# A change to a kernel

A Trainium2 kernel in raw Bass. Each change is traced through the code before it is run; then its result is given, and at the end why.

## The inputs

From the reference program:

~~~python
kernel_name = 'mk_macaron_d1_jaxref_r4_a535d3'
~~~

The reference program's inputs, by name, type and shape:

~~~text
L0_attn_x: float32 [1, 4096, 256]
L0_attn_WQ: float32 [16, 16, 256]
L0_attn_WK: float32 [16, 16, 256]
L0_attn_WV: float32 [16, 16, 256]
L0_attn_WO: float32 [16, 256, 16]
L0_ffn_W_exp: float32 [256, 1024]
L0_ffn_b_exp: float32 [1024]
L0_ffn_up_weights: float32 [10, 512, 2, 2]
L0_ffn_up_bias: float32 [1024]
L0_ffn_down_weights: float32 [10, 512, 2, 2]
L0_ffn_W_con: float32 [1024, 256]
L0_ffn_b_con: float32 [256]
L0_ffn_down_bias: float32 [256]
~~~

## The kernel

This version passes the check below. Parts that the changes do not touch are left out, as marked.

~~~python
import concourse.bass as bass
from concourse import mybir
from contextlib import ExitStack
f32 = mybir.dt.float32
bf16 = mybir.dt.bfloat16
ALU = mybir.AluOpType
ACT = mybir.ActivationFunctionType
AX = mybir.AxisListType
S, D, H, DH = 4096, 256, 16, 16
HID, STAGES = 1024, 10
P = 128
TILE = 512
NT = S // TILE
NB = S // P
BT = TILE // P
DK = D // P
HB = HID // P
INNER = 7
DV = DH + 1
PARTS = 3
GROUPS = 6
SC = GROUPS * DH
SM = SC + PARTS
EPS = 1e-5
CH = [(j, c) for j in range(NT - 1, -1, -1) for c in range(j, -1, -1)]
# ... lines 26 to 31 stand in the diff
Q32 = 32
def w_offset(s):
    return 32 * (2 ** s - 1)
W_LEN = w_offset(INNER)
INNER_DMAS = sum(min(HB, P // 2 ** (s + 1)) for s in range(INNER))
def program(nc, x, w_exp_t, up_w, up_b, down_w, w_con, b_con, down_b, wq, wk, wv, wo, out):
    ctx = ExitStack()
    with ctx:
        def sb(name, shape, dt=f32):
            return ctx.enter_context(nc.sbuf_tensor(name, shape, dt))
        def sem(name):
            return ctx.enter_context(nc.semaphore(name))
        X = sb("X", [P, NB, D])
        OA = sb("OA", [P, NB, D])
        V = sb("V", [P, NB, H, DV])
        QK = sb("QK", [P, 4 * S // 2])
        PG = sb("PG", [P, HB, TILE])
        PB = [[PG[:, 4 * i + 2 * k:4 * i + 2 * k + 2, :] for k in range(2)] for i in range(2)]
        SEL = sb("SEL", [P, Q32])
        VH = sb("VH", [P, NB, DV])
        MU = sb("MU", [P, DK, HID])
        MD = sb("MD", [P, HB, D])
        WQ, WK, WV, WO = (sb(n, [P, DK, D]) for n in ("WQ", "WK", "WV", "WO"))
        XN = sb("XN", [P, BT, D])
        XT = sb("XT", [P, DK, TILE])
# ... lines 57 to 62 stand in the diff
        ident = sb("ident", [P, P])
        identb = sb("identb", [P, P], bf16)
        beta = sb("beta", [P, INNER])
# ... lines 66 to 69 left out
        GB = sb("GB", [P, HB])
        OB = sb("OB", [P, D])
        OB2 = REST[0][:, 0:D]
        BNS = sb("BNS", [P, NB, 6])
        LN = sb("LN", [P, 4, NB])
        MEAN = sb("MEAN", [P, NB])
        RSTD = sb("RSTD", [P, NB])
        MXP = sb("MXP", [P, NB, NT])
        NEGM = sb("NEGM", [P, 3, NB // 2])
        MP = sb("MP", [P, 2, PARTS, NB // 2], bf16)
        MROW = [sb(f"MROW{i}", [PARTS * NB // 2, P], bf16) for i in range(2)]
        RC = sb("RC", [P, BT])
# ... lines 82 to 89 stand in the diff
        g_ = G[:, :, :].rearrange("p a b -> p (a b)")
        def fold_scratch(t):
            o = W_LEN
# ... lines 93 to 104 left out
        scratch = {n: nc.dram_tensor(f"{n}_parts", [PARTS, H * DH, S], bf16).ap() for n in "qk"}
# ... lines 106 to 109 left out
        a_up, a_down = sem("a_up"), sem("a_down")
        fold_ps, fold_ev, mix_a, mix_v, mu_ps, mu_ev = (
            sem(n) for n in ("fold_ps", "fold_ev", "mix_a", "mix_v", "mu_ps", "mu_ev"))
        at_ps, at_ev, md_ps, md_ev, gb_rdy, ob_rdy = (
# ... lines 114 to 119 stand in the diff
        parts_out = [sem(f"parts_out{i}") for i in range(2)]
        v_ps, v_ev = sem("v_ps"), sem("v_ev")
        att_init = sem("att_init")
        ld_cur = [sem(f"ld_cur{t}") for t in range(NT)]
        ld_nxt = [sem(f"ld_nxt{t}") for t in range(NT)]
# ... lines 125 to 128 left out
        pv_done = sem("pv_done")
        vh_rdy, mx_ps, mx_red, m_step, m_rdy, mt_ps, mt_ev = (
            sem(n) for n in ("vh_rdy", "mx_ps", "mx_red", "m_step", "m_rdy", "mt_ps", "mt_ev"))
        ot_ev, os_ps, os_ev, ot_ps = sem("ot_ev"), sem("os_ps"), sem("os_ev"), sem("ot_ps")
# ... lines 133 to 138 stand in the diff
            return bass.ds(t * BT, BT) if not isinstance(t, int) else slice(t * BT, (t + 1) * BT)
        def block_at(t, b):
            return bass.ds(t * BT + b, 1) if not isinstance(t, int) else slice(t * BT + b, t * BT + b + 1)
        def inner_product(eng, F, link):
            cur = F["a"][1]
            for s in range(INNER):
# ... lines 145 to 148 left out
                xa, xb = F["xa"][:, 0:HB * n], F["xb"][:, 0:HB * n]
# ... lines 150 to 187 left out
        def _(sp):
# ... lines 189 to 215 left out
                inner_weights(down_w, FD["w"], s, in_down)
            for i in range(2):
                sp.dma_start(WC[i].rearrange("p (b d) -> p b d", d=D),
# ... lines 219 to 232 stand in the diff
                def part(name, p0, n, rep):
                    s = scratch[name][p0:p0 + n, hs, ts]
                    return s.to_broadcast([rep, DH, TILE]) if rep > 1 else s
                for dst, name, r0, p0, n, rep in (
# ... lines 237 to 243 stand in the diff
                c0 = (1 - g) * (S // 2)
# ... lines 245 to 257 stand in the diff
                    sp.wait_ge(st_ps[1], h * NCH + LAST[j] + 1)
                    sp.sem_inc(passed[3], 1)
                    load_slice(CK, CQ, h + 1, j, ld_cur[j])
# ... lines 261 to 266 left out
                    if j == 3:
                        load_m(2 * h + 2, 0)
            with sp.Fori(0, H - 2) as h:
# ... lines 270 to 279 stand in the diff
        @block.gpsimd
        def _(pool):
            seq = [0]
# ... lines 283 to 300 left out
            pool.sem_inc(a_down, 1)
            pool.sem_inc(parts_done, FREE_REST)
            def add_bias(t, n):
                pool.wait_ge(xn_rdy, n + 1)
# ... lines 305 to 317 stand in the diff
                                            ALU.subtract).then_inc(parts_done, 1)
            def copy_v(h, j, done):
                pool.wait_ge(pv_done, done + FREE_PB)
                pool.sem_inc(passed[0], 1)
# ... lines 322 to 343 left out
            for j in range(NT - 1, 0, -1):
                nc.gpsimd.tensor_copy(VH[:, j * BT:(j + 1) * BT, :],
                                      V[:, j * BT:(j + 1) * BT, 0, :]).then_inc(vh_rdy, 1)
            with pool.Fori(0, H - 1) as h:
# ... lines 348 to 354 stand in the diff
            act.sem_inc(v_ev, FREE_V)
            for b in range(HB):
                act.wait_ge(fold_ps, b + 1)
                nc.scalar.activation(T0[:, b, :], bank(b, BW), ACT.Copy).then_inc(fold_ev, 1)
# ... lines 359 to 373 left out
            for i in range(2):
                act.wait_ge(at_ps, i + 1)
                nc.scalar.activation(AT[:, i * 512:(i + 1) * 512], bank(4 + i), ACT.Copy).then_inc(at_ev, 1)
            for i in range(4):
# ... lines 378 to 408 stand in the diff
                j, c = CH[n]
                act.wait_ge(pv_done, h * NCH + n + 1)
                for half in range(2):
# ... lines 412 to 428 left out
                        take_sums(h, j)
            with act.Fori(0, H - 1) as h:
# ... lines 431 to 444 stand in the diff
            def link(ins):
                seq[0] += 1
                ins.then_inc(dve_seq, 1)
                dve.wait_ge(dve_seq, seq[0])
# ... lines 449 to 457 left out
            for s in range(INNER):
                v = ident[:, :].rearrange("p (h b l) -> p h b l", b=2, l=2 ** s)[:, :, 1, :]
                last = nc.vector.tensor_reduce(beta[:, s:s + 1], v, AX.XY, ALU.add)
# ... lines 461 to 466 left out
            def stats(t, b):
                nc.vector.bn_stats(BNS[:, block_at(t, b), :].rearrange("p o s -> p (o s)"),
                                   X[:, block_at(t, b), :].rearrange("p o d -> p (o d)")).then_inc(bns_done, 1)
            for t in range(NT):
# ... lines 471 to 494 stand in the diff
                        dve.wait_ge(mix_v, HB * (k + 3 * down))
                    dve.wait_ge(mix_a, HB * 3 * down + i + 1)
                    nc.vector.scalar_tensor_tensor(mix_dst(down, k, b), mix_src(down, k, ib), wb,
                                                   TT[:, b, 0:D if down else BW], ALU.mult, ALU.add
# ... lines 499 to 503 left out
            nc.vector.tensor_tensor(GB[:, :], T1[:, :, D], UB[:, :], ALU.add).then_inc(gb_rdy, 1)
            dve.wait_ge(in_bias, 32)
            link(nc.vector.tensor_tensor(OB[:, :], OB[:, :], OB2[:, :], ALU.add))
            nc.vector.tensor_scalar(OB[:, :], OB[:, :], 0.5, None, ALU.mult).then_inc(ob_rdy, 1)
# ... lines 508 to 580 stand in the diff
                r = [NEGM[:, k, :] for k in range(3)]
                mp = [MP[:, grp, k, :] for k in range(PARTS)]
# ... lines 583 to 589 stand in the diff
                step(nc.vector.tensor_tensor(r[1], r[0], mp[0], ALU.subtract), 3)
                step(nc.vector.tensor_copy(mp[1], r[1]), 4)
                step(nc.vector.tensor_tensor(r[2], r[1], mp[1], ALU.subtract), 5)
                nc.vector.tensor_copy(mp[2], r[2]).then_inc(m_rdy, 1)
            def take_rows(i, grp):
                dve.wait_ge(mt_ps, i + 1)
                nc.vector.tensor_copy(MROW[grp][:, :], PS[0:PARTS * NB // 2, 7 * 512 + 256:7 * 512 + 256 + P // 2].bitcast(bf16)
                                      ).then_inc(mt_ev, 1)
# ... lines 598 to 601 left out
            def take_o(h, j):
# ... lines 603 to 606 left out
                nc.vector.reciprocal(RC[:, :], O[:, :, DH]).then_inc(o_rc, 1)
                dve.wait_ge(o_rc, q + 1)
# ... lines 609 to 636 stand in the diff
                            take_rows(2 * h + 2, 0)
                    if s == TB_AT:
                        take_rows(2 * h + 1, 1)
                if more:
                    split_maxima(h + 1, 1)
# ... lines 642 to 654 stand in the diff
            pe.sem_inc(y_ps, 1)
            pe.sem_inc(pv_done, FREE_PB)
            pe.sem_inc(os_ps, 1)
# ... lines 658 to 664 left out
            for i in range(4):
                for k in range(4):
                    last = nc.tensor.transpose(PS[:, i * 512 + k * P:i * 512 + (k + 1) * P],
# ... lines 668 to 670 left out
            for i in range(2):
                for k in range(4):
                    b = 4 * i + k
                    last = nc.tensor.transpose(PS[:, (4 + i) * 512 + k * P:(4 + i) * 512 + (k + 1) * P],
# ... lines 675 to 678 left out
            for i in range(4):
                for k in range(2):
                    b = 2 * i + k
# ... lines 682 to 746 stand in the diff
            def scores(h, n, half):
                j, c = CH[n]
                if half == 0 and j == NT - 1:
                    pe.wait_ge(ld_cur[c], h * SLICE + SLICE)
# ... lines 751 to 784 left out
            def add_tiles(h, j, more):
# ... lines 786 to 792 left out
                for b in range(BT):
                    last = mm(PS[b * Q32:(b + 1) * Q32, 7 * 512:7 * 512 + P], SEL[:, :], OTS[:, b * P:(b + 1) * P],
                              start=True, stop=True, skip_group_check=True)
                last.then_inc(os_ps, 1)
            def turn_sums(h, j):
# ... lines 798 to 811 stand in the diff
                pe.wait_ge(m_rdy, i + 1)
                pe.sem_inc(passed[2], 1)
                nc.tensor.transpose(PS[0:PARTS * NB // 2, 7 * 512 + 256:7 * 512 + 256 + P // 2].bitcast(bf16),
                                    MP[:, grp, :, :].rearrange("p a b -> p (a b)"), identb[:, :]).then_inc(mt_ps, 1)
            def turn(h, more):
                for s in range(LAG, NCH + LAG):
                    hs, n = slot(h, s)
# ... lines 819 to 852 stand in the diff
            scores(0, 1, 1)
            values(0, 0, 0)
            values(0, 0, 1)
# ... lines 856 to 869 stand in the diff
    import concourse.bacc as bacc
    from concourse.bass_utils import run_bass_kernel_spmd
# ... lines 872 to 894 left out
~~~

## The check

Each version is built for the chip and then run in the instruction-level simulator with its race detector on. The run must end, and the outputs must be finite and agree with the reference within bounds. A version can fail by a data race, a semaphore race, a deadlock, NaN or inf, wrong values, a read of memory that it has not written, or a refusal by the build. The simulator fills memory that was never written with NaN and refuses most reads of bytes that still belong to an earlier tile.

## Change 1, to the kernel above

~~~diff
--- before.py
+++ after.py
@@ -26,6 +26,9 @@
 NCH = len(CH)
 LAST = {j: max(n for n, (a, _) in enumerate(CH) if a == j) for j in range(NT)}
 NMX = NCH * BT
+MX0 = [[(CH.index((j, c)), qs) for c in range(j, -1, -1) for qs in range(BT)] for j in range(NT)]
+MX0_START = [sum(len(m) for m in MX0[:j]) for j in range(NT)]
+MX0_FIRST = BT * BT
 SLICE = 6 * 16
 LAG = 2
 TB_AT, TA_AT = 4, 30
@@ -57,6 +60,7 @@
         G = PG
         SP3 = [sb(f"SP{i}", [P, PARTS, TILE], bf16) for i in range(2)]
         REST = [sb(f"REST{i}", [P, TILE]) for i in range(2)]
+        XN2A, XT2A = (OA[:, 4 * i:4 * i + 4, :] for i in range(2))
         OTS = XT[:, 0, :]
         OS = XN[:, 0, 0:P]
         MASK = sb("MASK", [P, TILE + 3 * P], bf16)
@@ -82,8 +86,20 @@
         PS = ctx.enter_context(nc.psum_tensor("PS", [P, 8 * 512], f32))
         def bank(b, n=512):
             return PS[:, b * 512:b * 512 + n]
+        def y_bank(b):
+            return bank(6 + b % 2, D)
+        TURNS = [("h", t * HB + b) if b < HB else ("qk", (t - 1) * 4 + b - HB)
+                 for t in range(NT + 1) for b in range(HB + 4) if (t < NT or b >= HB) and (t or b < HB)]
+        def turn_bank(kind, i):
+            return 2 + TURNS.index((kind, i)) % 3
+        def before_in_bank(kind, i):
+            n = TURNS.index((kind, i))
+            return TURNS[n - 3] if n >= 3 else None
         def qk(i):
             return QK[:, i * (S // 2):(i + 1) * (S // 2)].bitcast(bf16)
+        XN2B = QK[:, 0:BT * D].rearrange("p (b d) -> p b d", b=BT)
+        XT2B = QK[:, BT * D:2 * BT * D].rearrange("p (k t) -> p k t", k=DK)
+        XT2A = XT2A.rearrange("p a b -> p (a b)").rearrange("p (k t) -> p k t", k=DK)
         CK, CQ, NK, NQ = (qk(i) for i in range(4))
         oa = OA[:, :, :].rearrange("p a b -> p (a b)")
         vv = V[:, :, :, :].rearrange("p a b c -> p (a b c)")
@@ -114,6 +130,7 @@
             sem(n) for n in ("at_ps", "at_ev", "md_ps", "md_ev", "gb_rdy", "ob_rdy"))
         bns_done, ln_step, var_rdy, std_rdy = sem("bns_done"), sem("ln_step"), sem("var_rdy"), sem("std_rdy")
         xn_rdy, tr_ps, xt_rdy, xb_rdy = sem("xn_rdy"), sem("tr_ps"), sem("xt_rdy"), sem("xb_rdy")
+        or_rdy = sem("or_rdy")
         h_ps, gelu_done, y_ps, y_ev = sem("h_ps"), sem("gelu_done"), sem("y_ps"), sem("y_ev")
         qk_ps, hi_done, rest_done, mid_done, parts_done = (
             sem(n) for n in ("qk_ps", "hi_done", "rest_done", "mid_done", "parts_done"))
@@ -133,6 +150,23 @@
         o_rc, o_ev, out_done = sem("o_rc"), sem("o_ev"), sem("out_done")
         passed = [sem(f"passed_{e}") for e in ("pool", "dve", "pe", "sp")]
         FREE_Y, FREE_H, FREE_QK, FREE_REST, FREE_V, FREE_MX, FREE_O, FREE_PB = 2, 4, 4, 2, 2, 2, 1, 2
+        def seq_f(t):
+            return 2 * t - 1 if t else 0
+        def seq_p(t):
+            return 2 * t + 2 if t < NT - 1 else 2 * NT - 1
+        def seq_w(t):
+            return 2 * NT + 2 * t
+        def seq_f2(t):
+            return 2 * NT + 2 * t + 1
+        def y_w(t):
+            return NT + 2 * t - 1
+        def y_f2(t):
+            return NT + 2 * t + 2
+        Y_W0, Y_LAST = NT, 3 * NT - 1
+        def mx0_beside(t):
+            late = [(t - 2, i) for i in range(MX0_FIRST, len(MX0[t - 2]))] if t >= 2 else []
+            soon = [(t - 1, i) for i in range(min(MX0_FIRST, len(MX0[t - 1])))] if 1 <= t < NT else []
+            return late, soon
         x_v = x.rearrange("(t b p) d -> t p b d", p=P, b=BT)
         out_v = out.rearrange("(t b p) d -> t p b d", p=P, b=BT)
         def tile_blocks(t):
@@ -219,14 +253,6 @@
                              w_con[i * 512:(i + 1) * 512, :].rearrange("(b p) d -> p b d", p=P)).then_inc(in_wc, 16)
             for d, w in ((WQ, wq), (WK, wk), (WV, wv), (WO, wo)):
                 sp.dma_start(d[:, :, :], w.rearrange("(k p) n -> p k n", p=P)).then_inc(in_proj, 16)
-            with sp.Fori(0, NT) as t:
-                for w in range(4):
-                    sp.wait_ge(parts_done, t * 4 + w + 1 + FREE_REST)
-                    dst = scratch["q" if w < 2 else "k"][:, (w % 2) * P:(w % 2 + 1) * P, bass.ds(t * TILE, TILE)]
-                    sp.dma_start(dst.rearrange("a p t -> p a t"), SP3[w % 2][:, :, :]).then_inc(parts_out[w % 2], 16)
-            for i in range(2):
-                sp.wait_ge(parts_out[i], 16 * (2 * NT + 1))
-            sp.wait_ge(att_init, 2)
             def load_slice(kt, qt, h, j, sig):
                 ts = slice(j * TILE, (j + 1) * TILE)
                 hs = bass.ds(h * DH, DH) if not isinstance(h, int) else slice(h * DH, (h + 1) * DH)
@@ -237,7 +263,17 @@
                         (kt, "k", 0, 0, 3, 1), (kt, "k", 3, 0, 2, 1), (kt, "k", 5, 0, 1, 1),
                         (qt, "q", 0, 0, 1, 3), (qt, "q", 3, 1, 1, 2), (qt, "q", 5, 2, 1, 1)):
                     g = max(n, rep)
-                    sp.dma_start(dst[r0 * DH:(r0 + g) * DH, ts], part(name, p0, n, rep)).then_inc(sig, 16)
+                    if dst is not None:
+                        sp.dma_start(dst[r0 * DH:(r0 + g) * DH, ts], part(name, p0, n, rep)).then_inc(sig, 16)
+            for t in range(NT):
+                for w in range(4):
+                    sp.wait_ge(parts_done, t * 4 + w + 1 + FREE_REST)
+                    dst = scratch["q" if w < 2 else "k"][:, (w % 2) * P:(w % 2 + 1) * P, t * TILE:(t + 1) * TILE]
+                    sp.dma_start(dst.rearrange("a p t -> p a t"), SP3[w % 2][:, :, :]).then_inc(parts_out[w % 2], 16)
+                for i in range(2):
+                    sp.wait_ge(parts_out[i], 16 * (2 * t + 3))
+                load_slice(NK, NQ, 0, t, ld_nxt[t])
+                load_slice(CK, CQ, 0, t, ld_cur[t])
             def load_m(i, g):
                 sp.wait_ge(mt_ev, i + 1)
                 half = NB // 2
@@ -245,13 +281,13 @@
                 for p in range(PARTS):
                     sp.dma_start(CQ[SC + p:SC + p + 1, c0:c0 + S // 2], MROW[g][p * half:(p + 1) * half, :]
                                  ).then_inc(m_ld[g], 16)
-            for j in range(NT - 1, -1, -1):
-                load_slice(NK, NQ, 0, j, ld_nxt[j])
-            for j in range(NT - 1, -1, -1):
-                load_slice(CK, CQ, 0, j, ld_cur[j])
-            for j in range(NT - 1, -1, -1):
-                sp.wait_ge(mx_ps, BT * LAST[j] + BT)
-                load_slice(NK, NQ, 1, j, ld_nxt[j])
+            sp.wait_ge(mx_ps, MX0_START[NT - 1])
+            for j in range(NT - 1):
+                load_slice(None, NQ, 1, j, ld_nxt[j])
+            for c in range(NT - 1, -1, -1):
+                sp.wait_ge(mx_ps, MX0_START[NT - 1] + BT * (NT - c))
+                load_slice(NK, None, 1, c, ld_nxt[c])
+            load_slice(None, NQ, 1, NT - 1, ld_nxt[NT - 1])
             load_m(0, 0)
             def head_loads(h, more):
                 for j in range(NT - 1, -1, -1):
@@ -270,10 +306,13 @@
                 head_loads(h, True)
             head_loads(H - 2, False)
             load_m(2 * H - 1, 1)
-            with sp.Fori(0, NT) as t:
-                sp.wait_ge(y_ev, (t + 2 * NT) * BT + BT + FREE_Y)
+            with sp.Fori(0, NT - 1) as t:
+                sp.wait_ge(y_ev, y_f2(t) * BT + BT + FREE_Y)
                 sp.dma_start(out.rearrange("(b p) d -> p b d", p=P)[:, bass.ds(t * BT, BT), :],
                              X[:, bass.ds(t * BT, BT), :]).then_inc(out_done, 16)
+            sp.wait_ge(y_ev, 3 * NT * BT + FREE_Y)
+            sp.dma_start(out.rearrange("(b p) d -> p b d", p=P)[:, NB - BT:NB, :], X[:, NB - BT:NB, :]
+                         ).then_inc(out_done, 16)
             sp.wait_ge(out_done, 16 * NT)
             for g in range(2):
                 sp.wait_ge(m_ld[g], 48 * H)
@@ -305,13 +344,12 @@
                 nc.gpsimd.tensor_tensor(X[:, tile_blocks(t), :], X[:, tile_blocks(t), :],
                                         OB[:, :].unsqueeze(1).to_broadcast([P, BT, D]), ALU.add).then_inc(xb_rdy, 1)
             pool.wait_ge(ob_rdy, 1)
-            with pool.Fori(0, NT) as t:
-                add_bias(t, t)
-            with pool.Fori(0, NT) as t:
-                for w in range(4):
-                    u = t * 4 + w
+            for t in range(NT + 1):
+                if t < NT:
+                    add_bias(t, seq_f(t))
+                for u in range((t - 1) * 4, t * 4) if t else ():
+                    w = u % 4
                     pool.wait_ge(rest_done, u + 1 + FREE_QK)
-                    pool.sem_inc(passed[0], 1)
                     nc.gpsimd.tensor_copy(SP3[w % 2][:, 1, :], REST[w % 2][:, :]).then_inc(mid_done, 1)
                     pool.wait_ge(mid_done, u + 1)
                     nc.gpsimd.tensor_tensor(SP3[w % 2][:, 2, :], REST[w % 2][:, :], SP3[w % 2][:, 1, :],
@@ -348,7 +386,7 @@
                 head_masks(h, True)
             head_masks(H - 1, False)
             with pool.Fori(0, NT) as t:
-                add_bias(t, t + 3 * NT)
+                add_bias(t, t + 2 * NT)
         @block.scalar
         def _(act):
             act.sem_inc(gelu_done, FREE_H)
@@ -378,31 +416,36 @@
                 act.wait_ge(md_ps, i + 1)
                 nc.scalar.activation(MD[:, 2 * i:2 * i + 2, :].rearrange("p a b -> p (a b)"), bank(4 + i), ACT.Copy,
                                      scale=0.5).then_inc(md_ev, 1)
-            def std(k):
+            def std(k, cols):
                 act.wait_ge(var_rdy, k + 1)
-                nc.scalar.activation(LN[:, 3, :], LN[:, 2, :], ACT.Sqrt).then_inc(std_rdy, 1)
+                nc.scalar.activation(LN[:, 3, cols], LN[:, 2, cols], ACT.Sqrt).then_inc(std_rdy, 1)
             def gelus(n, y):
                 act.wait_ge(y_ps, y * BT + 1)
                 for b in range(HB):
                     act.wait_ge(h_ps, n * HB + b + 1)
-                    nc.scalar.activation(G[:, b, :], bank(2 + b % 4), ACT.Gelu, bias=GB[:, b:b + 1]
+                    src = bank(turn_bank("h", n * HB + b) if isinstance(n, int) and n < NT else 2 + b % 4)
+                    nc.scalar.activation(G[:, b, :], src, ACT.Gelu, bias=GB[:, b:b + 1]
                                          ).then_inc(gelu_done, 1)
-            std(0)
+            std(0, slice(0, NB))
             act.wait_ge(gb_rdy, 1)
             act.wait_ge(md_ev, 4)
-            with act.Fori(0, NT) as t:
-                gelus(t, t)
-            std(1)
-            with act.Fori(0, NT) as t:
+            def project(t):
                 for w in range(4):
                     act.wait_ge(parts_out[w % 2], (t * 2 + w // 2) * 16 + 16)
                     act.wait_ge(qk_ps, t * 4 + w + 1)
-                    nc.scalar.activation(SP3[w % 2][:, 0, :], bank(2 + w), ACT.Copy).then_inc(hi_done, 1)
+                    nc.scalar.activation(SP3[w % 2][:, 0, :], bank(turn_bank("qk", t * 4 + w)), ACT.Copy).then_inc(hi_done, 1)
                 for b in range(BT):
                     act.wait_ge(v_ps, t * BT + b + 1)
-                    nc.scalar.activation(V[:, bass.ds(t * BT + b, 1), :, 0:DH].rearrange("p o h v -> p (o h) v"),
-                                         bank(6 + b % 2, D).rearrange("p (h v) -> p h v", v=DH), ACT.Copy
+                    nc.scalar.activation(V[:, t * BT + b, :, 0:DH],
+                                         y_bank(b).rearrange("p (h v) -> p h v", v=DH), ACT.Copy
                                          ).then_inc(v_ev, 1)
+            for t in range(NT + 1):
+                if t:
+                    std(t, slice(0, BT))
+                if t < NT:
+                    gelus(t, t)
+                if t:
+                    project(t - 1)
             act.sem_inc(exp_done[0], 1)
             act.sem_inc(exp_done[1], 1)
             def exps(h, n):
@@ -431,14 +474,17 @@
                 turn(h, True)
             turn(H - 1, False)
             def o_rows(t):
-                act.wait_ge(tr_ps, t + 2 * NT)
-                nc.scalar.activation(XN[:, :, :], OA[:, tile_blocks(t), :], ACT.Copy).then_inc(xn_rdy, 1)
+                if not isinstance(t, int):
+                    act.wait_ge(tr_ps, seq_w(t - 1) + 1)
+                nc.scalar.activation(XN2B[:, :, :], OA[:, tile_blocks(t), :], ACT.Copy).then_inc(or_rdy, 1)
             act.wait_ge(o_ev, H * NT + FREE_O)
-            with act.Fori(0, NT) as t:
-                o_rows(t)
-            std(2)
-            with act.Fori(0, NT) as t:
-                gelus(t + NT, t + 2 * NT)
+            o_rows(0)
+            std(NT + 1, slice(0, BT))
+            with act.Fori(0, NT - 1) as t:
+                o_rows(t + 1)
+                gelus(t + NT, y_f2(t) - 1)
+                std(t + NT + 2, slice(0, BT))
+            gelus(2 * NT - 1, Y_LAST)
         @block.vector
         def _(dve):
             seq = [0]
@@ -471,24 +517,25 @@
                 dve.wait_ge(x_in[t], 16)
                 for b in range(BT):
                     stats(t, b)
-            def finish_stats(k):
+            def finish_stats(k, cols, w, done, before_std=()):
                 def step(ins, n):
                     ins.then_inc(ln_step, 1)
-                    dve.wait_ge(ln_step, 6 * k + n)
-                me, mo = BNS[:, :, 1], BNS[:, :, 4]
-                ve, vo = BNS[:, :, 2], BNS[:, :, 5]
-                dve.wait_ge(bns_done, NB * (k + 1))
-                nc.vector.tensor_tensor(LN[:, 0, :], me, mo, ALU.add)
-                step(nc.vector.tensor_tensor(LN[:, 1, :], me, mo, ALU.subtract), 1)
-                nc.vector.tensor_scalar(MEAN[:, :], LN[:, 0, :], 0.5, None, ALU.mult)
-                step(nc.vector.tensor_tensor(LN[:, 2, :], LN[:, 1, :], LN[:, 1, :], ALU.mult), 2)
-                step(nc.vector.tensor_tensor(LN[:, 0, :], ve, vo, ALU.add), 3)
-                step(nc.vector.tensor_scalar(LN[:, 1, :], LN[:, 0, :], 1.0 / D, EPS, ALU.mult, ALU.add), 4)
-                nc.vector.scalar_tensor_tensor(LN[:, 2, :], LN[:, 2, :], 0.25, LN[:, 1, :], ALU.mult, ALU.add
-                                               ).then_inc(var_rdy, 1)
+                    dve.wait_ge(ln_step, 5 * k + n)
+                L = [LN[:, i, 0:w] for i in range(4)]
+                me, mo = BNS[:, cols, 1], BNS[:, cols, 4]
+                ve, vo = BNS[:, cols, 2], BNS[:, cols, 5]
+                dve.wait_ge(bns_done, done)
+                nc.vector.tensor_tensor(L[0], me, mo, ALU.add)
+                step(nc.vector.tensor_tensor(L[1], me, mo, ALU.subtract), 1)
+                nc.vector.tensor_scalar(MEAN[:, cols], L[0], 0.5, None, ALU.mult)
+                step(nc.vector.tensor_tensor(L[2], L[1], L[1], ALU.mult), 2)
+                step(nc.vector.tensor_tensor(L[0], ve, vo, ALU.add), 3)
+                step(nc.vector.tensor_scalar(L[1], L[0], 1.0 / D, EPS, ALU.mult, ALU.add), 4)
+                nc.vector.scalar_tensor_tensor(L[2], L[2], 0.25, L[1], ALU.mult, ALU.add).then_inc(var_rdy, 1)
+                for item in before_std:
+                    maximum0(*item)
                 dve.wait_ge(std_rdy, k + 1)
-                step(nc.vector.reciprocal(RSTD[:, :], LN[:, 3, :]), 5)
-                step(nc.vector.tensor_copy(LN[:, 0, :], RSTD[:, :]), 6)
+                step(nc.vector.reciprocal(RSTD[:, cols], L[3]), 5)
             def mix_v_side(down):
                 for i, (k, b, ia, ib, wa, wb) in enumerate(mix_steps(down)):
                     if b == 0 and (k or down):
@@ -508,73 +555,90 @@
             dve.wait_ge(mu_ps, 4)
             dve.wait_ge(gb_rdy, 1)
             mix_v_side(1)
-            finish_stats(0)
-            def normalize(t, n):
-                if not (isinstance(n, int) and n == 0):
-                    dve.wait_ge(tr_ps, n)
+            finish_stats(0, slice(0, NB), NB, NB)
+            def normalize(dst, t, before):
+                if before is not None:
+                    dve.wait_ge(tr_ps, before)
                 for b in range(BT):
                     last = nc.vector.tensor_scalar(
-                        XN[:, b, :], X[:, block_at(t, b), :].rearrange("p o d -> p (o d)"),
+                        dst[:, b, :], X[:, block_at(t, b), :].rearrange("p o d -> p (o d)"),
                         MEAN[:, block_at(t, b)], RSTD[:, block_at(t, b)], ALU.subtract, ALU.mult)
                 last.then_inc(xn_rdy, 1)
-            def take_transposed(n):
-                dve.wait_ge(tr_ps, n + 1)
+            def take_transposed(dst, seq):
+                dve.wait_ge(tr_ps, seq + 1)
                 for k in range(DK):
-                    last = nc.vector.tensor_copy(XT[:, k, :], bank(k))
+                    last = nc.vector.tensor_copy(dst[:, k, :], bank(k))
                 last.then_inc(xt_rdy, 1)
-            def residual(t, y, bias, with_stats):
-                if bias is not None:
-                    dve.wait_ge(xb_rdy, bias + 1)
+            def residual_block(t, y, b, beside=()):
+                for item in beside:
+                    maximum0(*item)
+                dve.wait_ge(y_ps, y * BT + b + 2)
+                xb = X[:, block_at(t, b), :].rearrange("p o d -> p (o d)")
+                nc.vector.tensor_tensor(xb, y_bank(b), xb, ALU.add).then_inc(y_ev, 1)
+            def residual_stats(t, y):
                 for b in range(BT):
-                    dve.wait_ge(y_ps, y * BT + b + 2)
-                    xb = X[:, block_at(t, b), :].rearrange("p o d -> p (o d)")
-                    nc.vector.tensor_tensor(xb, bank(6 + b % 2, D), xb, ALU.add).then_inc(y_ev, 1)
-                if with_stats:
-                    for b in range(BT):
-                        dve.wait_ge(y_ev, y * BT + b + 1 + FREE_Y)
-                        stats(t, b)
-            def ffn(n0, y0, bias0, with_stats):
-                normalize(0, n0)
-                take_transposed(n0)
-                with dve.Fori(0, NT - 1) as t:
-                    normalize(t + 1, t + n0 + 1)
-                    take_transposed(t + n0 + 1)
-                    residual(t, t + y0, t + bias0, with_stats)
-                residual(NT - 1, NT - 1 + y0, NT - 1 + bias0, with_stats)
-            ffn(0, 0, 0, True)
-            nc.vector.memset(V[:, :, :, DH:DV], 1.0)
-            dve.wait_ge(xn_rdy, NT)
-            finish_stats(1)
-            def rests(t):
+                    dve.wait_ge(y_ev, y * BT + b + 1 + FREE_Y)
+                    stats(t, b)
+            def rests(t, beside=()):
                 for w in range(4):
+                    for item in beside[3 * w:3 * w + 3]:
+                        maximum0(*item)
                     u = t * 4 + w
                     dve.wait_ge(hi_done, u + 1)
                     dve.wait_ge(parts_done, u + 1)
-                    nc.vector.tensor_tensor(REST[w % 2][:, :], bank(2 + w), SP3[w % 2][:, 0, :], ALU.subtract
+                    nc.vector.tensor_tensor(REST[w % 2][:, :], bank(turn_bank("qk", u)), SP3[w % 2][:, 0, :], ALU.subtract
                                             ).then_inc(rest_done, 1)
-            normalize(0, NT)
-            take_transposed(NT)
-            with dve.Fori(0, NT - 1) as t:
-                rests(t)
-                normalize(t + 1, t + NT + 1)
-                take_transposed(t + NT + 1)
-            rests(NT - 1)
-            nc.vector.memset(CK[96:SM, :], 1.0).then_inc(att_init, 1)
-            dve.wait_ge(v_ev, NT * BT + FREE_V)
-            nc.vector.memset(bank(6), 0.0).then_inc(att_init, 1)
-            def maximum(g, n, qs):
+            def maximum0(j, i):
+                n, qs = MX0[j][i]
+                maximum(MX0_START[j] + i, n, qs, 5)
+            def maximum(seq, n, qs, b):
                 j, c = CH[n]
-                dve.wait_ge(mx_ps, g * NMX + n * BT + qs + 1)
+                dve.wait_ge(mx_ps, seq + 1)
                 dst = MXP[:, BT * j + qs, c:c + 1]
                 if j == c:
                     w = (qs + 1) * P
-                    s = bank(4 + qs % 2, w)
+                    s = bank(b, w)
                     dve.sem_inc(passed[1], 1)
                     nc.vector.tensor_tensor_reduce(out=s, in0=s, in1=MASK[:, 3 * P - qs * P:3 * P - qs * P + w],
                                                    scale=1.0, scalar=-3e38, op0=ALU.add, op1=ALU.max,
                                                    accum_out=dst).then_inc(mx_red, 1)
                 else:
-                    nc.vector.tensor_reduce(dst, bank(4 + qs % 2), AX.X, ALU.max).then_inc(mx_red, 1)
+                    nc.vector.tensor_reduce(dst, bank(b), AX.X, ALU.max).then_inc(mx_red, 1)
+            dve.wait_ge(at_ps, 2)
+            nc.vector.memset(V[:, :, :, DH:DV], 1.0)
+            normalize(XN, 0, None)
+            take_transposed(XT, seq_f(0))
+            for t in range(NT + 1):
+                late, soon = mx0_beside(t)
+                if t:
+                    finish_stats(t, slice((t - 1) * BT, t * BT), BT, NB + t * BT, late[0:2] if t < NT else ())
+                    normalize(XN2A, t - 1, seq_p(t - 2) + 1 if t > 1 else None)
+                if t < NT:
+                    for item in late[2:3]:
+                        maximum0(*item)
+                if t + 1 < NT:
+                    normalize(XN, t + 1, seq_f(t) + 1)
+                if t < NT:
+                    for item in late[3:6]:
+                        maximum0(*item)
+                if t:
+                    take_transposed(XT2A, seq_p(t - 1))
+                    if t < NT:
+                        for item in late[6:]:
+                            maximum0(*item)
+                    rests(t - 1, late if t == NT else ())
+                if t + 1 < NT:
+                    take_transposed(XT, seq_f(t + 1))
+                if t < NT:
+                    dve.wait_ge(xb_rdy, t + 1)
+                    for b in range(BT):
+                        residual_block(t, t, b, soon[BT * b:BT * b + BT])
+                    residual_stats(t, t)
+            nc.vector.memset(CK[96:SM, :], 1.0).then_inc(att_init, 1)
+            for i, (n, qs) in enumerate(MX0[NT - 1]):
+                maximum(MX0_START[NT - 1] + i, n, qs, 4 + qs % 2)
+            dve.wait_ge(v_ev, NT * BT + FREE_V)
+            nc.vector.memset(bank(6), 0.0).then_inc(att_init, 1)
             def split_maxima(g, grp):
                 i = 2 * g + grp
                 nb = NB // 2
@@ -583,7 +647,8 @@
                 def step(ins, k):
                     ins.then_inc(m_step, 1)
                     dve.wait_ge(m_step, i * 5 + k)
-                dve.wait_ge(mx_red, g * NMX + (LAST[4] + 1) * BT * (1 - grp) + NMX * grp + FREE_MX)
+                ready = (LAST[4] + 1) * BT if grp == 0 and not isinstance(g, int) else NMX
+                dve.wait_ge(mx_red, g * NMX + ready + FREE_MX)
                 step(nc.vector.tensor_reduce(r[0], MXP[:, (1 - grp) * nb:(2 - grp) * nb, :], AX.X, ALU.max,
                                              negate=True), 1)
                 step(nc.vector.tensor_copy(mp[0], r[0]), 2)
@@ -609,28 +674,25 @@
                 hs = slice(h * DH, (h + 1) * DH) if isinstance(h, int) else bass.ds(h * DH, DH)
                 nc.vector.tensor_tensor(OA[:, j * BT:(j + 1) * BT, hs], O[:, :, 0:DH],
                                         RC[:, :].unsqueeze(2).to_broadcast([P, BT, DH]), ALU.mult).then_inc(o_ev, 1)
-            for n in range(NCH):
-                for qs in range(BT):
-                    maximum(0, n, qs)
-                if n == LAST[4]:
-                    split_maxima(0, 0)
-                if n == TA_AT - LAG:
-                    take_rows(0, 0)
+            split_maxima(0, 0)
+            take_rows(0, 0)
             split_maxima(0, 1)
+            def head_maximum(g, n, qs):
+                maximum(g * NMX + n * BT + qs, n, qs, 4 + qs % 2)
             def turn(h, more):
                 for s in range(LAG, NCH + LAG):
                     done = chain(h, s)
                     if more:
-                        maximum(h + 1, s - LAG, 0)
+                        head_maximum(h + 1, s - LAG, 0)
                     for d in done:
                         take_added(*d)
                     if more:
-                        maximum(h + 1, s - LAG, 1)
+                        head_maximum(h + 1, s - LAG, 1)
                     for d in done:
                         take_o(*d)
                     if more:
-                        maximum(h + 1, s - LAG, 2)
-                        maximum(h + 1, s - LAG, 3)
+                        head_maximum(h + 1, s - LAG, 2)
+                        head_maximum(h + 1, s - LAG, 3)
                         if s - LAG == LAST[4]:
                             split_maxima(h + 1, 0)
                         if s == TA_AT:
@@ -642,13 +704,27 @@
             with dve.Fori(0, H - 1) as h:
                 turn(h, True)
             turn(H - 1, False)
-            take_transposed(2 * NT)
+            def projected(t, y):
+                for b in range(BT):
+                    residual_block(t, y, b)
+                residual_stats(t, y)
+                finish_stats(t + NT + 1, tile_blocks(t), BT, 2 * NB + t * BT + BT)
+            take_transposed(XT2B, seq_w(0))
+            projected(0, Y_W0)
+            normalize(XN, 0, None)
+            take_transposed(XT, seq_f2(0))
             with dve.Fori(0, NT - 1) as t:
-                residual(t, t + NT, None, True)
-                take_transposed(t + 2 * NT + 1)
-            residual(NT - 1, 2 * NT - 1, None, True)
-            finish_stats(2)
-            ffn(3 * NT, 2 * NT, NT, False)
+                take_transposed(XT2B, seq_w(t + 1))
+                projected(t + 1, y_w(t + 1))
+                normalize(XN, t + 1, seq_f2(t) + 1)
+                dve.wait_ge(xb_rdy, t + NT + 1)
+                for b in range(BT - 1):
+                    residual_block(t, y_f2(t), b)
+                take_transposed(XT, seq_f2(t + 1))
+                residual_block(t, y_f2(t), BT - 1)
+            dve.wait_ge(xb_rdy, 2 * NT)
+            for b in range(BT):
+                residual_block(NT - 1, Y_LAST, b)
         @block.tensor
         def _(pe):
             mm = nc.tensor.matmul
@@ -682,65 +758,99 @@
                     last = mm(PS[:, (4 + i) * 512 + k * D:(4 + i) * 512 + (k + 1) * D], AT[:, b * P:(b + 1) * P],
                               T1[:, b, 0:D], start=True, stop=True)
                 last.then_inc(md_ps, 1)
-            def transposes(n):
-                pe.wait_ge(xn_rdy, n + 1)
-                if not (isinstance(n, int) and n == 0):
-                    pe.wait_ge(xt_rdy, n)
+            def transposes(src, src_rdy, n, seq):
+                pe.wait_ge(src_rdy, n + 1)
+                if not (isinstance(seq, int) and seq == 0):
+                    pe.wait_ge(xt_rdy, seq)
                 for k in range(DK):
                     for b in range(BT):
                         last = nc.tensor.transpose(PS[:, k * 512 + b * P:k * 512 + (b + 1) * P],
-                                                   XN[:, b, k * P:(k + 1) * P], ident[:, :])
+                                                   src[:, b, k * P:(k + 1) * P], ident[:, :])
                 last.then_inc(tr_ps, 1)
-            def up(n, x):
-                pe.wait_ge(xt_rdy, x + 1)
-                for b in range(HB):
-                    pe.wait_ge(gelu_done, n * HB + b + 1)
-                    for k in range(DK):
-                        last = mm(bank(2 + b % 4), MU[:, k, b * P:(b + 1) * P], XT[:, k, :],
-                                  start=(k == 0), stop=(k == DK - 1))
-                    last.then_inc(h_ps, 1)
-            def y_out(y, lhs, rhs, nk):
-                for b in range(BT):
-                    pe.wait_ge(y_ev, y * BT + b + 1)
-                    for k in range(nk):
-                        last = mm(bank(6 + b % 2, D), lhs[:, k, b * P:(b + 1) * P], rhs[:, k, :],
-                                  start=(k == 0), stop=(k == nk - 1))
-                    last.then_inc(y_ps, 1)
-            def down(n, y):
-                pe.wait_ge(gelu_done, n * HB + HB + FREE_H)
-                y_out(y, G, MD, HB)
-            def ffn(n0, x0, y0):
-                transposes(x0)
-                with pe.Fori(0, NT - 1) as t:
-                    up(t + n0, t + x0)
-                    transposes(t + x0 + 1)
-                    down(t + n0, t + y0)
-                up(NT - 1 + n0, NT - 1 + x0)
-                down(NT - 1 + n0, NT - 1 + y0)
+            def turn_free(kind, i):
+                before = before_in_bank(kind, i)
+                if before and before[0] == "h":
+                    pe.wait_ge(gelu_done, before[1] + 1 + FREE_H)
+                elif before:
+                    pe.wait_ge(rest_done, before[1] + 1 + FREE_QK)
+            def up_block(b, dst):
+                for k in range(DK):
+                    last = mm(dst, MU[:, k, b * P:(b + 1) * P], XT[:, k, :],
+                              start=(k == 0), stop=(k == DK - 1))
+                last.then_inc(h_ps, 1)
+            def y_block(b, lhs, rhs, nk, beside=()):
+                for k in range(nk):
+                    last = mm(y_bank(b), lhs[:, k, b * P:(b + 1) * P], rhs[:, k, :],
+                              start=(k == 0), stop=(k == nk - 1))
+                    if k % 2:
+                        for item in beside[k // 2:k // 2 + 1]:
+                            maximum0(*item)
+                last.then_inc(y_ps, 1)
+            def maximum0(j, i):
+                seq = MX0_START[j] + i
+                if i == 0:
+                    pe.wait_ge(ld_nxt[j], SLICE)
+                pe.wait_ge(mx_red, seq + FREE_MX)
+                maximum(seq, *MX0[j][i], 5)
+            def maximum(seq, n, qs, b):
+                j, c = CH[n]
+                w = (qs + 1) * P if j == c else TILE
+                mm(bank(b, w), NQ[0:SC, (BT * j + qs) * P:(BT * j + qs + 1) * P],
+                   NK[0:SC, c * TILE:c * TILE + w], start=True, stop=True).then_inc(mx_ps, 1)
             pe.wait_ge(mu_ev, 4)
             pe.wait_ge(md_ev, 4)
-            ffn(0, 0, 0)
             pe.wait_ge(in_proj, 64)
-            def project(t):
-                pe.wait_ge(xt_rdy, t + NT + 1)
-                for w in range(4):
-                    pe.wait_ge(rest_done, t * 4 + w + 1)
-                    for k in range(DK):
-                        last = mm(bank(2 + w), (WQ if w < 2 else WK)[:, k, (w % 2) * P:(w % 2 + 1) * P], XT[:, k, :],
-                                  start=(k == 0), stop=(k == DK - 1))
-                    last.then_inc(qk_ps, 1)
-                for b in range(BT):
-                    pe.wait_ge(v_ev, t * BT + b + 1)
-                    for k in range(DK):
-                        last = mm(bank(6 + b % 2, D), XT[:, k, b * P:(b + 1) * P], WV[:, k, :],
-                                  start=(k == 0), stop=(k == DK - 1))
-                    last.then_inc(v_ps, 1)
-            transposes(NT)
-            with pe.Fori(0, NT - 1) as t:
-                project(t)
-                transposes(t + NT + 1)
-            project(NT - 1)
+            transposes(XN, xn_rdy, seq_f(0), seq_f(0))
+            for t in range(NT + 1):
+                late, soon = mx0_beside(t)
+                if t < NT:
+                    pe.wait_ge(xt_rdy, seq_f(t) + 1)
+                    for b in range(HB):
+                        if t and b == 6:
+                            transposes(XN2A, xn_rdy, seq_p(t - 1), seq_p(t - 1))
+                        turn_free("h", t * HB + b)
+                        up_block(b, bank(turn_bank("h", t * HB + b)))
+                        for item in late[b:b + 1]:
+                            maximum0(*item)
+                else:
+                    transposes(XN2A, xn_rdy, seq_p(t - 1), seq_p(t - 1))
+                if t:
+                    pe.wait_ge(xt_rdy, seq_p(t - 1) + 1)
+                    for w in range(4):
+                        u = (t - 1) * 4 + w
+                        turn_free("qk", u)
+                        for k in range(DK):
+                            last = mm(bank(turn_bank("qk", u)), (WQ if w < 2 else WK)[:, k, (w % 2) * P:(w % 2 + 1) * P],
+                                      XT2A[:, k, :], start=(k == 0), stop=(k == DK - 1))
+                        last.then_inc(qk_ps, 1)
+                        if t == NT:
+                            for item in late[3 * w:3 * w + 3]:
+                                maximum0(*item)
+                if t + 1 < NT:
+                    transposes(XN, xn_rdy, seq_f(t + 1), seq_f(t + 1))
+                if t:
+                    for b in range(BT):
+                        if b < 2:
+                            pe.wait_ge(y_ev, (t - 1) * BT + b + 2 + 1 + FREE_Y)
+                        else:
+                            pe.wait_ge(v_ev, (t - 1) * BT + b + 1)
+                        for k in range(DK):
+                            last = mm(y_bank(b), XT2A[:, k, b * P:(b + 1) * P], WV[:, k, :],
+                                      start=(k == 0), stop=(k == DK - 1))
+                        last.then_inc(v_ps, 1)
+                if t < NT:
+                    pe.wait_ge(gelu_done, t * HB + HB + FREE_H)
+                    for b in range(BT):
+                        if b < 2 and t:
+                            pe.wait_ge(v_ev, (t - 1) * BT + b + 3 + FREE_V)
+                        else:
+                            pe.wait_ge(y_ev, t * BT + b + 1)
+                        y_block(b, G, MD, HB, soon[BT * b:BT * b + BT])
             pe.wait_ge(rest_done, 4 * NT + FREE_QK)
+            pe.wait_ge(ld_nxt[NT - 1], SLICE)
+            for i, (n, qs) in enumerate(MX0[NT - 1]):
+                pe.wait_ge(mx_red, MX0_START[NT - 1] + i + 1)
+                maximum(MX0_START[NT - 1] + i, n, qs, 4 + qs % 2)
             pe.wait_ge(v_ev, NT * BT + FREE_V)
             pe.wait_ge(att_init, 2)
             pe.wait_ge(const_rdy, 3)
@@ -798,14 +908,12 @@
                 q = h * NT + (NT - 1 - j)
                 pe.wait_ge(os_ev, q + 2)
                 nc.tensor.transpose(PS[:, 7 * 512 + P:7 * 512 + 2 * P], OS[:, :], ident[:, :]).then_inc(ot_ps, 1)
-            def maximum(g, n, qs):
+            def head_maximum(g, n, qs):
                 j, c = CH[n]
                 if qs == 0 and j == NT - 1:
                     pe.wait_ge(ld_nxt[c], g * SLICE + SLICE)
-                w = (qs + 1) * P if j == c else TILE
                 pe.wait_ge(mx_red, g * NMX + n * BT + qs + 1)
-                mm(bank(4 + qs % 2, w), NQ[0:SC, (BT * j + qs) * P:(BT * j + qs + 1) * P],
-                   NK[0:SC, c * TILE:c * TILE + w], start=True, stop=True).then_inc(mx_ps, 1)
+                maximum(g * NMX + n * BT + qs, n, qs, 4 + qs % 2)
             def rows(i, grp, evacuated):
                 if evacuated is not None:
                     pe.wait_ge(o_ev, evacuated)
@@ -819,34 +927,30 @@
                     ahead = s < NCH or more
                     done = chain(h, s)
                     if more:
-                        maximum(h + 1, s - LAG, 0)
+                        head_maximum(h + 1, s - LAG, 0)
                     if ahead:
                         scores(hs, n, 0)
                     for d in done:
                         add_tiles(*d, more)
                     if more:
-                        maximum(h + 1, s - LAG, 1)
+                        head_maximum(h + 1, s - LAG, 1)
                     if ahead:
                         scores(hs, n, 1)
                     for d in done:
                         turn_sums(*d)
                     if more:
-                        maximum(h + 1, s - LAG, 2)
+                        head_maximum(h + 1, s - LAG, 2)
                     if s <= NCH or more:
                         values(*slot(h, s - 1), 0)
                     if more:
-                        maximum(h + 1, s - LAG, 3)
+                        head_maximum(h + 1, s - LAG, 3)
                     if s <= NCH or more:
                         values(*slot(h, s - 1), 1)
                     if more and s == TA_AT:
                         rows(2 * h + 2, 0, h * NT + 4 + FREE_O)
                     if s == TB_AT:
                         rows(2 * h + 1, 1, h * NT + FREE_O)
-            for n in range(NCH):
-                for qs in range(BT):
-                    maximum(0, n, qs)
-                if n == TA_AT - LAG:
-                    rows(0, 0, None)
+            rows(0, 0, None)
             scores(0, 0, 0)
             scores(0, 0, 1)
             scores(0, 1, 0)
@@ -856,14 +960,32 @@
             with pe.Fori(0, H - 1) as h:
                 turn(h, True)
             turn(H - 1, False)
-            transposes(2 * NT)
+            def y_blocks(y, blocks, lhs, rhs, nk):
+                for b in blocks:
+                    pe.wait_ge(y_ev, y * BT + b + 1)
+                    y_block(b, lhs, rhs, nk)
+            def up2(t, ahead):
+                pe.wait_ge(xt_rdy, seq_f2(t) + 1)
+                for b in range(HB):
+                    if b == 6 and ahead:
+                        transposes(XN2B, or_rdy, t + 1, seq_w(t + 1))
+                    pe.wait_ge(gelu_done, (t + NT) * HB + b + 1)
+                    up_block(b, bank(2 + b % 4))
+            transposes(XN2B, or_rdy, 0, seq_w(0))
+            pe.wait_ge(xt_rdy, seq_w(0) + 1)
+            y_blocks(Y_W0, range(BT), XT2B, WO, DK)
+            transposes(XN, xn_rdy, 2 * NT, seq_f2(0))
             with pe.Fori(0, NT - 1) as t:
-                pe.wait_ge(xt_rdy, t + 2 * NT + 1)
-                y_out(t + NT, XT, WO, DK)
-                transposes(t + 2 * NT + 1)
-            pe.wait_ge(xt_rdy, 3 * NT)
-            y_out(2 * NT - 1, XT, WO, DK)
-            ffn(NT, 3 * NT, 2 * NT)
+                up2(t, True)
+                pe.wait_ge(xt_rdy, seq_w(t + 1) + 1)
+                y_blocks(y_w(t + 1), range(BT), XT2B, WO, DK)
+                pe.wait_ge(gelu_done, (t + NT) * HB + HB + FREE_H)
+                y_blocks(y_f2(t), range(BT - 1), G, MD, HB)
+                transposes(XN, xn_rdy, t + 2 * NT + 1, seq_f2(t + 1))
+                y_blocks(y_f2(t), range(BT - 1, BT), G, MD, HB)
+            up2(NT - 1, False)
+            pe.wait_ge(gelu_done, 2 * NT * HB + FREE_H)
+            y_blocks(Y_LAST, range(BT), G, MD, HB)
 def kernel(L0_attn_x, L0_attn_WQ, L0_attn_WK, L0_attn_WV, L0_attn_WO, L0_ffn_W_exp, L0_ffn_b_exp,
            L0_ffn_up_weights, L0_ffn_up_bias, L0_ffn_down_weights, L0_ffn_W_con, L0_ffn_b_con, L0_ffn_down_bias):
     import numpy as np
~~~

### Trace

1. Hunks in order.
 - Constants: `MX0`, `MX0_START`, `MX0_FIRST=16`.
 - `XN2A`/`XT2A` lie in OA blocks 0-7; `XN2B`/`XT2B` lie in QK f32 columns 0-2047 (CK).
 - `y_bank` is 6/7; `TURNS` puts up-projection and QK outputs on banks 2-4.
 - New `or_rdy`; numbering `seq_f/p/w/f2` and `y_w/y_f2`.
 - SP: per-tile part stores followed by head-0 loads; split NQ/NK reloads; output waits.
 - Pool: bias and parts merged, one `passed[0]` increment gone.
 - ACT: `std` by columns, `project` merged, `o_rows` into XN2B.
 - DVE: `finish_stats` by columns, early V memset, head-0 maxima in bank 5, merged loops.
 - PE: the matching order.

2. Transpose numbering. `seq_f` gives 0,1,3,5,...,13 and `seq_p` gives 2,4,...,14,15. PE issues f0; trip 0 f1; trip 1 p0=2 at b==6, then f2=3; trip 7 p6=14; trip 8 p7=15. DVE normalizes in the same order: XN(0), XN(1), XN2A(0), XN(2). So `pe.wait_ge(src_rdy, n + 1)` with n=seq matches, and `xt_rdy >= seq` means the previous eviction of banks 0/1 is done. Phase 3: w0=16, f2(0)=17, w1=18, ..., w7=30, f2(7)=31, the same order on PE and DVE. `xn_rdy` stands at 16 after phase 1, and `transposes(XN, xn_rdy, 2 * NT, ...)` waits for 17. Consistent.

3. Can XT be overwritten while up(t) reads it? `take_transposed(XT, seq_f(t+1))` waits for a transpose PE issues after up(t); the Trainium skill's TensorE page says matmuls complete in program order. XT2A is last read by the V projection of the trip before, ahead of the next p transpose. Closed.

4. Banks 2-4. TURNS: 8 h of t=0, then 8 h plus 4 qk per t, then 4 qk. PE issues in that order. `turn_free` waits `gelu_done >= i+1+4` or `rest_done >= i+1+4`, both counted above a start of 4, so the third-previous user has been evacuated. At t=2, h b=0..2 follow qk u=1..3 of tile 0, whose rests DVE ran in trip 1. `gelus` and `rests` use the same `turn_bank`. Closed.

5. Banks 6/7. V blocks b<2 wait `y_ev >= (t-1)*4+b+5`: residual blocks 2 and 3 of tile t-1, with 2 as the start. V blocks 2,3 wait `v_ev >= (t-1)*4+b+1`: V blocks 0,1 evicted. y blocks 0,1 wait `v_ev >= (t-1)*4+b+5`: V blocks 2,3 evicted. For t=0, `y_ev >= 1, 2` is met by the initial 2. Each bank alternates cleanly.

6. Head-0 maxima order. Lengths of MX0[j] are 4(j+1). t=1 takes j=0 (4 items), t=7 takes late j=5 items 16..23 (8) and soon j=6 items 0..15, t=8 takes j=6 items 16..27 (12). PE emits late one after each up block, at most 8; DVE takes 2, 1, 3, then the rest: the same sequence. `pe.wait_ge(mx_red, seq + FREE_MX)` makes bank 5 single-buffered. Then j=7 starts at 112: item 112 uses bank 4, free by the `rest_done` wait; item 113 in bank 5 waits for mx_red 114, i.e. items through 111 reduced. Head 1 starts at 144=NMX. The counts close.

7. Do DVE and PE wait on each other within a trip, say t=7? DVE sends `var_rdy`, reduces late 0,1 (PE needs only up b=0,1, whose banks came from trip 6), then waits `std_rdy`. ACT does `std(7)` before `gelus(7)`, so it is free after `project(5)`, whose v_ps came in PE trip 6. Late 2 needs up b=2, late 3-5 need gelus 0-2. XN2A is normalized before late 2, so the transpose at b==6 finds it; DVE takes XT2A before late 6,7. No cycle.

8. Soon items need `ld_nxt[t-1]`, hence SP's loads after parts(t-1). Pool makes those after `add_bias(t)`, from `rests(t-1)`, which DVE runs before its residual; ACT's hi copies follow gelus(t), which need only up(t). PE stalls inside a y group, but bank 5 is a different bank from the open group in 6/7, so the zero region is separate. At t=8 DVE takes three late items before each rest, PE three after each qk; qk w=3 needs rest w=0, reached. No cycle.

9. SP. After trip t, `parts_out[i]` is 16+32(t+1)=16(2t+3), exactly the wait, so DRAM parts have landed before the loads read them. Reloads: mx_ps 112 means every j<7 maximum is finished, so NQ slices 0..6 are free; j=7 reads NQ slice 7 and NK slices 7..0, and `112 + 4*(8-c)` frees NK slice c. NQ slice 7 goes last. Each `ld_nxt` gains 48+48=96, and PE passed 96 before any second-round increment. No mixed wait.

10. SP's `att_init` wait went. Memset CK rows 96..98 versus load rows 0..95: disjoint. Earlier scratch in QK was last used before the parts chain (PE, ACT, DVE and Pool all past the fold). Closed.

11. LayerNorm. Five steps per call, k=0..8, then 9..16; ACT's `std` uses 0, 1..8, 9, 10..16. `bns_done` waits 32, 32+4t, then 64+4t+4. The dropped copy step had no reader in the printed lines. MEAN precedes the awaited reciprocal on the FIFO Vector queue, with several ops and waits between.

12. Phase 3 y indices: W0=8, then 9/10, 11/12, ..., 21/22, last 23. `gelus(t+NT, y_f2(t)-1)` waits for index 8+2t, the previous down projection, so G is free. ACT runs o_rows(t+1), gelus, std; PE's transpose W(t+1) at b==6 needs only o_rows(t+1); DVE's std comes after gelus, which need only up2. PE's f2(t+1) transpose sits after F2 blocks 0-2, and DVE takes it before residual block 3. No cycle. SP's outputs wait `y_f2(t)*4+6`, the last 98 = 96+2. XN2B over CK begins after the last `o_ev`, past all score matmuls.

13. V memset now follows `dve.wait_ge(at_ps, 2)` rather than the whole FFN. Could PE's remaining MD matmuls still read fold data in V? The placement of T1 and AT is in left-out lines; the added wait covers what the AT transposes read. That stays open but unsupported as a fault.

14. MASK: formerly PE's `const_rdy >= 3` preceded every maximum; now bank-5 maxima precede it. Is DVE's MASK read at t=1 unordered? Pool's constants are in left-out lines. If they stand ahead of its bias loop, DVE has waited `xb_rdy >= 1` in trip 0, and a later Pool instruction complete on all cores means each finished its earlier share. This too cannot be settled fully.

15. Weighing: every printed count, bank and wait agrees, and no cycle appears. The riskiest new accesses are the bank-5 maxima beside open groups, closed by `pe.wait_ge(mx_red, seq + FREE_MX)`, and the early V memset, guarded by `at_ps`. The forecast is a pass; if it fails, a data race over V scratch or MASK is the likeliest.

Verdict before the run: it passes the check (chance of passing: 74 in 100).

### Result

The version passed the check.

## Why change 1 passed

A near version failed with a data race:

~~~text
PsumBankConflict: PSUM bank conflict (core 0): DVE READ(PS) and the earlier PE WRITE(PS) both use PSUM bank 6, partitions 0-31, and nothing orders them: the earlier instruction is PE instruction #88 and engine DVE is only synchronized with PE instructions through #80.
Prior Instruction I-4746 :  PE Matmult out=[dt.float32@PS_set+3328:[[4096, 128], [1, 256]]] in=[dt.float32@MD_set+1792:[[2048, 128], [1, 256]], dt.float32@PG_set+3712:[[4096, 128], [1, 128]]] start_tensor_calc=False stop_tensor_calc=True tile_size=(128, 128) tile_position=(0, 0)  update:S[y_ps]++1
[cut]
~~~

From that version to this one (the hunks that bear on the fault; 5 others are left out):

~~~diff
--- before.py
+++ after.py
@@ -87,6 +87,13 @@
         def bank(b, n=512):
             return PS[:, b * 512:b * 512 + n]
-        def y_half(b):
-            return PS[:, 6 * 512 + (b % 2) * D:6 * 512 + (b % 2 + 1) * D]
+        def y_bank(b):
+            return bank(6 + b % 2, D)
+        TURNS = [("h", t * HB + b) if b < HB else ("qk", (t - 1) * 4 + b - HB)
+                 for t in range(NT + 1) for b in range(HB + 4) if (t < NT or b >= HB) and (t or b < HB)]
+        def turn_bank(kind, i):
+            return 2 + TURNS.index((kind, i)) % 3
+        def before_in_bank(kind, i):
+            n = TURNS.index((kind, i))
+            return TURNS[n - 3] if n >= 3 else None
         def qk(i):
             return QK[:, i * (S // 2):(i + 1) * (S // 2)].bitcast(bf16)
@@ -426,9 +434,9 @@
                     act.wait_ge(parts_out[w % 2], (t * 2 + w // 2) * 16 + 16)
                     act.wait_ge(qk_ps, t * 4 + w + 1)
-                    nc.scalar.activation(SP3[w % 2][:, 0, :], bank(2 + w), ACT.Copy).then_inc(hi_done, 1)
+                    nc.scalar.activation(SP3[w % 2][:, 0, :], bank(turn_bank("qk", t * 4 + w)), ACT.Copy).then_inc(hi_done, 1)
                 for b in range(BT):
                     act.wait_ge(v_ps, t * BT + b + 1)
                     nc.scalar.activation(V[:, t * BT + b, :, 0:DH],
-                                         y_half(b).rearrange("p (h v) -> p h v", v=DH), ACT.Copy
+                                         y_bank(b).rearrange("p (h v) -> p h v", v=DH), ACT.Copy
                                          ).then_inc(v_ev, 1)
             for t in range(NT + 1):
@@ -567,5 +575,5 @@
                 dve.wait_ge(y_ps, y * BT + b + 2)
                 xb = X[:, block_at(t, b), :].rearrange("p o d -> p (o d)")
-                nc.vector.tensor_tensor(xb, y_half(b), xb, ALU.add).then_inc(y_ev, 1)
+                nc.vector.tensor_tensor(xb, y_bank(b), xb, ALU.add).then_inc(y_ev, 1)
             def residual_stats(t, y):
                 for b in range(BT):
@@ -579,9 +587,9 @@
                     dve.wait_ge(hi_done, u + 1)
                     dve.wait_ge(parts_done, u + 1)
-                    nc.vector.tensor_tensor(REST[w % 2][:, :], bank(2 + w), SP3[w % 2][:, 0, :], ALU.subtract
+                    nc.vector.tensor_tensor(REST[w % 2][:, :], bank(turn_bank("qk", u)), SP3[w % 2][:, 0, :], ALU.subtract
                                             ).then_inc(rest_done, 1)
             def maximum0(j, i):
                 n, qs = MX0[j][i]
-                maximum(MX0_START[j] + i, n, qs, 7)
+                maximum(MX0_START[j] + i, n, qs, 5)
             def maximum(seq, n, qs, b):
                 j, c = CH[n]
@@ -759,12 +768,18 @@
                                                    src[:, b, k * P:(k + 1) * P], ident[:, :])
                 last.then_inc(tr_ps, 1)
-            def up_block(b):
+            def turn_free(kind, i):
+                before = before_in_bank(kind, i)
+                if before and before[0] == "h":
+                    pe.wait_ge(gelu_done, before[1] + 1 + FREE_H)
+                elif before:
+                    pe.wait_ge(rest_done, before[1] + 1 + FREE_QK)
+            def up_block(b, dst):
                 for k in range(DK):
-                    last = mm(bank(2 + b % 4), MU[:, k, b * P:(b + 1) * P], XT[:, k, :],
+                    last = mm(dst, MU[:, k, b * P:(b + 1) * P], XT[:, k, :],
                               start=(k == 0), stop=(k == DK - 1))
                 last.then_inc(h_ps, 1)
             def y_block(b, lhs, rhs, nk, beside=()):
                 for k in range(nk):
-                    last = mm(y_half(b), lhs[:, k, b * P:(b + 1) * P], rhs[:, k, :],
+                    last = mm(y_bank(b), lhs[:, k, b * P:(b + 1) * P], rhs[:, k, :],
                               start=(k == 0), stop=(k == nk - 1))
                     if k % 2:
@@ -777,5 +792,5 @@
                     pe.wait_ge(ld_nxt[j], SLICE)
                 pe.wait_ge(mx_red, seq + FREE_MX)
-                maximum(seq, *MX0[j][i], 7)
+                maximum(seq, *MX0[j][i], 5)
             def maximum(seq, n, qs, b):
                 j, c = CH[n]
@@ -826,5 +836,5 @@
                             pe.wait_ge(v_ev, (t - 1) * BT + b + 1)
                         for k in range(DK):
-                            last = mm(y_half(b), XT2A[:, k, b * P:(b + 1) * P], WV[:, k, :],
+                            last = mm(y_bank(b), XT2A[:, k, b * P:(b + 1) * P], WV[:, k, :],
                                       start=(k == 0), stop=(k == DK - 1))
                         last.then_inc(v_ps, 1)
~~~

The easiest place to break is the pair of output blocks that PE and DVE handle at the same time. `pe.wait_ge(y_ev, t * BT + b + 1)`, with `y_ev` starting at 2, lets block 1 of tile 0 be written before block 0 is read; in later tiles the `v_ev` wait for blocks 0 and 1 allows the same. That is sound only if the two blocks lie in different banks, and `y_bank`, `bank(6 + b % 2, D)`, puts them in 6 and 7. Block 2 returns to bank 6 only after block 0's `y_ev`.

The near version used `y_half`, which starts at column 3072 or 3328. Both are in bank 6 (512 fp32 columns).

The message's matmul writes `PS_set+3328` from `MD_set+1792` (7·256) and `PG_set+3712` (7·512+128): k=7 of block 1. DVE is synchronized through PE #80, eight matmuls earlier, which fits the end of block 0. The reader is therefore likely `residual_block` on block 0; the message does not name its line.

The deciding rule is on the skill's PSUM page: two engines in one bank and quadrant collide even at disjoint columns. The message applies it per bank and partitions 0-31.

Bank 7 is free for this because the head-0 maxima that `maximum0` issues moved from 7 to 5, where `pe.wait_ge(mx_red, seq + FREE_MX)` keeps one in flight.

On a chip. No chip run of this version is shown, and a pass in the simulator leaves that open.

The trace in hindsight. The forecast was right. Step 5 decided it: its recounted `y_ev` and `v_ev` thresholds show each of banks 6 and 7 emptied before reuse, and step 6 covers bank 5. It did not spell out that blocks 0 and 1 overlap in time.

One step is false. Step 12 says of `gelus` "waits for index 8+2t, the previous down projection"; at t=0 index 8 is `Y_W0`, the output projection, and the last down projection is index 7, already past. For t≥1 the words hold.

Steps 13 and 14 rested on left-out lines; the pass shows no race there in the simulator, for the V memset or MASK. The starts of `parts_out` and `rest_done` in steps 4 and 9 were also unprinted.

To carry over. When a change repacks PSUM outputs that one engine writes while another reads, check that blocks allowed in flight together sit in different banks or quadrants, since disjoint columns of one bank and quadrant still collide. Then recount the release wait for every bank that takes a new user.
